# A spacer memset ahead of each indirect gather in `gather_group` on the GpSimd queue, with its own buffer and semaphore

A Trainium2 kernel in raw Bass, reviewed for correctness before it was run.

## The reference

~~~python
import numpy as np
import jax
import jax.numpy as jnp
def _softmax(x, axis=-1):
    return jax.nn.softmax(x, axis=axis)
def _gelu(x):
    return jax.nn.gelu(x, approximate=True)
def _silu(x):
    return jax.nn.silu(x)
def _sigmoid(x):
    return jax.nn.sigmoid(x)
def _layernorm(x, axis=-1, eps=1e-05):
    m = jnp.mean(x, axis=axis, keepdims=True)
    v = jnp.var(x, axis=axis, keepdims=True)
    return (x - m) / jnp.sqrt(v + eps)
def _scatter_add(tgt, idx, src, axis=0):
    return tgt.at[idx].add(src)
def _segment_sum(src, seg, n):
    return jax.ops.segment_sum(src, seg, n)
kernel_name = 'mk_gnn_preln_d1_gnn_r8_d8cb73'
def setup_inputs(seed: int=0):
    np.random.seed(seed)
    _w = jnp.asarray
    def _rec_inputs():
        import jax
        import jax.numpy as jnp
        _gk = jax.random.key(seed)
        x = -0.0001006 + 1 * jax.random.normal(jax.random.fold_in(_gk, 1), (12500, 48), jnp.float32)
        src = jax.random.randint(jax.random.fold_in(_gk, 2), (400000,), 0, 12500, jnp.int32)
        dst = jnp.minimum((12500 * jax.random.uniform(jax.random.fold_in(_gk, 3), (400000,)) ** 2.0).astype(jnp.int32), 99999)
        _o = jnp.argsort(dst, stable=True)
        src = src[_o]
        dst = dst[_o]
        edge_attr_32 = 0.000189758 + 1.00013 * jax.random.normal(jax.random.fold_in(_gk, 11), (400000, 32), jnp.float32)
        return (x, src, dst, edge_attr_32)
    x, src, dst, edge_attr_32 = _rec_inputs()
    def _L0_gnn_setup():
        import jax, jax.numpy as jnp
        import numpy as np
        N_NODES = 12500
        key = jax.random.key(seed)
        k1, k2, k3, k4, k5, k6 = jax.random.split(key, 6)
        node_dim, edge_dim, hidden = (48, 32, 128)
        E = 200000
        x = jax.random.normal(k1, (N_NODES, node_dim), dtype=jnp.float32)
        edge_index = jax.random.randint(k2, (2, E), 0, N_NODES, dtype=jnp.int64)
        edge_attr = jax.random.normal(k3, (E, edge_dim), dtype=jnp.float32)
        in_dim = 2 * node_dim + edge_dim
        s1 = 1.0 / np.sqrt(in_dim)
        s2 = 1.0 / np.sqrt(hidden)
        W1 = jax.random.uniform(k4, (in_dim, hidden), minval=-s1, maxval=s1, dtype=jnp.float32)
        b1 = jax.random.uniform(k5, (hidden,), minval=-s1, maxval=s1, dtype=jnp.float32)
        W2 = jax.random.uniform(k6, (hidden, node_dim), minval=-s2, maxval=s2, dtype=jnp.float32)
        b2 = jnp.zeros((node_dim,), dtype=jnp.float32)
        return {'x': x, 'edge_index': edge_index, 'edge_attr': edge_attr, 'W1': W1, 'b1': b1, 'W2': W2, 'b2': b2}
    _L0_gnn_all = _L0_gnn_setup()
    _L0_gnn_in = {k: v for k, v in _L0_gnn_all.items() if k in ('W1', 'b1', 'W2', 'b2')}
    del _L0_gnn_all
    return {'x': x, 'src': src, 'dst': dst, 'edge_attr_32': edge_attr_32, 'L0_gnn_W1': _L0_gnn_in['W1'], 'L0_gnn_b1': _L0_gnn_in['b1'], 'L0_gnn_W2': _L0_gnn_in['W2'], 'L0_gnn_b2': _L0_gnn_in['b2']}
def reference(x, src, dst, edge_attr_32, L0_gnn_W1, L0_gnn_b1, L0_gnn_W2, L0_gnn_b2):
    import jax
    import jax.numpy as jnp
    def _L0_gnn_ref(x, edge_index, edge_attr, W1, b1, W2, b2):
        import jax, jax.numpy as jnp
        import numpy as np
        N_NODES = 12500
        src, dst = (edge_index[0], edge_index[1])
        x_i = x[dst]
        x_j = x[src]
        tmp = jnp.concatenate([x_i, x_j, edge_attr], axis=1)
        h = jax.nn.relu(tmp @ W1 + b1)
        msg = h @ W2 + b2
        out = jax.ops.segment_sum(msg, dst, num_segments=N_NODES)
        return out
    edge_index = jnp.stack([src, dst])
    h = jnp.maximum(_layernorm(x, axis=-1), 0.0)
    x = x + _L0_gnn_ref(h, edge_index, edge_attr_32, L0_gnn_W1, L0_gnn_b1, L0_gnn_W2, L0_gnn_b2)
    return x
_drawn_inputs = setup_inputs
def setup_inputs(seed=0):
    import zlib
    import numpy as np
    out = dict(_drawn_inputs(seed))
    spreads = {'L0_gnn_b2': (0.0, 0.1)}
    factors = {}
    for name, (base, spread) in spreads.items():
        noise = np.random.default_rng([zlib.crc32(name.encode()), seed]).standard_normal(out[name].shape)
        drawn = base * np.exp(spread * noise) if base else spread * noise
        out[name] = jnp.asarray(drawn.astype(out[name].dtype))
    for name, factor in factors.items():
        out[name] = (out[name] * factor).astype(out[name].dtype)
    return out
~~~

## The kernel before

This version passed the check below.

Parts that the change does not touch are left out, as marked.

~~~python
from contextlib import ExitStack
import concourse.bass as bass
from concourse import mybir
F32 = mybir.dt.float32
I32 = mybir.dt.int32
F32R = mybir.dt.float32r
ALU = mybir.AluOpType
ACT = mybir.ActivationFunctionType
AX = mybir.AxisListType
ds = bass.ds
P = 128
BANK = 512
TILES = 4
SLOTS = 4
WIN = 48
EPS = 1e-5
PAD_NODE = 64
PERIOD = 16
BLOCKS = 9
RUN_PARTS = (6, 5)
RUN_BLOCKS = (5, 4)
PARTS = sum(RUN_PARTS)
LOW_BITS = 12
SPLIT_BITS = 6
WORD_SHIFT = 12
FIELD_SHIFT = 24
FIELD_MARK = 1 << FIELD_SHIFT + SPLIT_BITS - 1
HT_SLOTS = 4
EARLY = 16
EARLY_A = 32
EARLY_B = 8
EARLY_C = 24
FOLD = 4
LEAD = 4
STEP_TILES = (3, 3)
ROUND = len(STEP_TILES)
IDX_SLOTS = 2 * SLOTS
IDX_AHEAD = 3
ROUND_TILES = sum(STEP_TILES)
LEAD_TILES = LEAD // ROUND * ROUND_TILES
GATHER_TILES = PERIOD // ROUND * ROUND_TILES
CYCLE_TILES = GATHER_TILES + TILES
CYCLES = 58
EXTRA = 14
EXTRA_TILES = EXTRA // ROUND * ROUND_TILES
PAD_TILES = 5
COUNT_PIECES = PERIOD
ALL_TILES = EARLY * TILES + LEAD_TILES + CYCLES * CYCLE_TILES - TILES + EXTRA_TILES
def gnn(nc, x_rows, x_main, x_last, x_t, src_t, src_p, dst_t, dst_n, edge_t, w1, b1, w2, b2, out_t):
# ... lines 50 to 72 left out
    e_row = 64
    k_rows = e_row + edge_feat
    h_rows = 2 * feat + 1
    late = 16
    late_groups = late + 2
    front = n_nodes * 95 // 100
    pieces = 5
    front_piece = front // pieces
    gen_cols, gen_k = 500, 5
    rounds = n_nodes // (gen_cols * gen_k)
    assert hidden == P and 0 < last < P and feat == WIN and k_rows <= P
    assert chunks * chunk_tiles == node_tiles and chunk_tiles == 2 * units
    assert n_tiles == ALL_TILES and cycles > EARLY + 5
    assert BLOCKS * PARTS >= node_tiles and RUN_PARTS[0] * words <= BANK and 2 * runs == PERIOD
    assert sum(RUN_BLOCKS) == BLOCKS
    assert PERIOD == 4 * SLOTS and LEAD == SLOTS and early_tiles == EARLY_A + EARLY_B + EARLY_C
    assert rounds * gen_cols * gen_k == n_nodes and front_piece * pieces == front
    a_table = nc.dram_tensor("a_table", [padded, hidden], F32).ap()
    b_table = nc.dram_tensor("b_table", [padded, hidden], F32).ap()
    dst_row = nc.dram_tensor("dst_row", [P, n_tiles], F32).ap()
    key_row = nc.dram_tensor("key_row", [P, p_cols], F32).ap()
    base_row = nc.dram_tensor("base_row", [1, groups], F32).ap()
    ctx = ExitStack()
    with ctx:
        def sb(name, shape, dt=F32):
            return ctx.enter_context(nc.sbuf_tensor(name, shape, dt))
        def sem(name):
            return ctx.enter_context(nc.semaphore(name))
        nodes = sb("nodes", [P, padded])
        src_sb = sb("src_sb", [P, n_tiles], I32)
        dst_sb = sb("dst_sb", [P, n_tiles], I32)
        dst_rel = sb("dst_rel", [P, n_tiles])
        gath = sb("gath", [P, SLOTS, TILES, hidden])
        lhs = sb("lhs", [k_rows, SLOTS, e_cols])
        rhs = sb("rhs", [k_rows, SLOTS, hidden])
        onehot = sb("onehot", [P, IDX_SLOTS, STEP_TILES[0], WIN])
        deg = sb("deg", [WIN, SLOTS])
        deg_diag = sb("deg_diag", [P, 2, FOLD * WIN])
        sums = sb("sums", [P, FOLD * WIN])
        sums_p = sb("sums_p", [P, WIN])
        idx = sb("idx", [P, IDX_SLOTS, STEP_TILES[0]], I32)
        work = sb("work", [P, node_tiles * feat])
        h_tab = sb("h_tab", [P, BLOCKS * PARTS, words], F32R)
        early_c = sb("early_c", [P, EARLY_C, feat])
        early_stat = sb("early_stat", [P, 5, early_tiles])
        p_hot_sb = sb("p_hot", [P, 2 * chunk_tiles * 2 * feat], F32R)
        early_now = sb("early_now", [P, TILES, feat])
        p_h = sb("p_h", [P, TILES, feat])
        rhs_p = sb("rhs_p", [P, hidden])
        p_b2_deg = sb("p_b2_deg", [P, feat])
        p_deg = sb("p_deg", [P, 1])
        key_sb = sb("key_sb", [P, 3, max(p_cols, chunk_tiles * whole // 2)])
        key_iota = sb("key_iota", [P, BLOCKS])
        part_from = sb("part_from", [P, PARTS + 1])
        sq_sb = sb("sq_sb", [P, 16, feat])
        stat = sb("stat", [P, 5, chunk_tiles])
        ident_r = sb("ident_r", [P, P], F32R)
        h_t = sb("h_t", [h_rows, HT_SLOTS, 2 * P], F32R)
        w_raw = sb("w_raw", [h_rows, 2, hidden])
        w_ab = sb("w_ab", [h_rows, 2, 2, hidden], F32R)
        w2_wide = sb("w2_wide", [hidden, P])
        b2_wide = sb("b2_wide", [P, P])
        ident = sb("ident", [P, P])
        ones_col = sb("ones_col", [P, 1])
        iota_gen = sb("iota_gen", [P, gen_cols])
        iota_part = sb("iota_part", [P, 1])
        base_f = sb("base_f", [1, groups])
        base_i = sb("base_i", [1, groups], I32)
        covered = sb("covered", [P, 1])
        counted = sb("counted", [P, COUNT_PIECES])
        flag = sb("flag", [1, 1], I32)
        late_min = sb("late_min", [1, 2])
        settled = sb("settled", [1, 1], I32)
        gen_idx = sb("gen_idx", [P, 2], I32)
        gen_dst = sb("gen_dst", [P, 2])
        gen_rel = sb("gen_rel", [P, gen_k])
        gen_off = sb("gen_off", [P, gen_k])
        gen_msg = sb("gen_msg", [P, feat])
        w2_sb, b2_bc = w2_wide[:, 0:feat], b2_wide[:, 0:feat]
        out_sb = nodes[0:feat, 0:n_nodes]
        half_stage = chunk_tiles * 2 * hidden
        ab_stage = nodes[:, 0:2 * half_stage].rearrange("p (b j t h) -> p b j t h", b=2, j=chunk_tiles, t=2)
        win_at = 2 * half_stage
        slot_cols = [STEP_TILES[u % ROUND] * P for u in range(SLOTS)]
        slot_at = [win_at + sum(slot_cols[0:u]) for u in range(SLOTS)]
        dst_bc = [nodes[e_row:e_row + WIN, slot_at[u]:slot_at[u] + slot_cols[u]] for u in range(SLOTS)]
        first_at = win_at + sum(slot_cols)
        first_node = nodes[e_row:e_row + WIN, first_at:first_at + groups]
        bc_at = first_at + groups
        base_bc = nodes[:, bc_at:bc_at + groups]
        early_at = bc_at + groups
        early_a = nodes[:, early_at:early_at + EARLY_A * feat].rearrange("p (t f) -> p t f", f=feat)
        gath_cols = gath[:].rearrange("p s t h -> p (s t h)")
        early_b = gath_cols[:, SLOTS * e_cols - EARLY_B * feat:SLOTS * e_cols].rearrange("p (t f) -> p t f", f=feat)
        assert EARLY_B * feat <= e_cols
        pack_low = (key_sb[:, 0:2, :].rearrange("p a c -> p (a c)")[:, 0:chunk_tiles * whole],
                    onehot[:].rearrange("p s t w -> p (s t w)")[:, 0:chunk_tiles * whole])
        spread_i = sq_sb[:].rearrange("p t f -> p (t f)")[:, 0:chunk_tiles * whole].rearrange(
            "p (j w) -> p j w", w=whole).bitcast(I32)
        h_pair = p_hot_sb[:].rearrange("p (b j f) -> p b j f", b=2, j=chunk_tiles)
        early_h = dst_sb[:, 0:early_tiles * feat].bitcast(F32).rearrange("p (t f) -> p t f", f=feat)
        early_parts = ((early_b, 0, EARLY_B), (early_a[:, 0:16, :], EARLY_B, 16), (early_a[:, 16:32, :], EARLY_B + 16, 16),
                       (early_c[:, 0:12, :], EARLY_B + EARLY_A, 12), (early_c[:, 12:24, :], EARLY_B + EARLY_A + 12, 12))
        held = EARLY_B + EARLY_A + 12
        p_dst_bc = nodes[e_row:e_row + WIN, 0:e_cols]
        dst_nat = dst_rel[:]
        gen_oh = h_tab[:].rearrange("p q f -> p (q f)")[:, 0:gen_k * gen_cols].rearrange("p (k c) -> p k c", k=gen_k)
        x_sb = work[:].rearrange("p (j f) -> p j f", f=feat)
        x_sb_i = x_sb.bitcast(I32)
        at = 0
        def part(cols):
            nonlocal at
            at += cols
            assert at <= node_tiles * feat
            return work[:, at - cols:at]
        p_hot = p_hot_sb[:, 0:2 * BLOCKS * P].rearrange("p (b i e) -> p b i e", b=2, i=BLOCKS)
        p_key = part(e_cols)
        assert e_cols <= chunk_tiles * feat
        p_sel = part(2 * PARTS * words).rearrange("p (b w j) -> p b w j", b=2, j=PARTS)
        p_words = part(TILES * words).rearrange("p (t w) -> p t w", t=TILES)
        p_words_i = p_words.bitcast(I32)
        p_low = part(TILES * whole).rearrange("p (t w) -> p t w", t=TILES).bitcast(I32)
        p_bits = part(TILES * whole).rearrange("p (t w) -> p t w", t=TILES).bitcast(I32)
        p_h_i = p_h[:].bitcast(I32)
        p_above = part((PARTS + 1) * TILES).rearrange("p (j t) -> p j t", t=TILES)
        p_mask = part(PARTS * TILES).rearrange("p (j t) -> p j t", t=TILES)
        p_lhs = part(e_cols)
        p_r = part(e_cols).rearrange("p (t h) -> p t h", t=TILES)
        p_onehot = part(TILES * WIN).rearrange("p (t w) -> p t w", t=TILES)
        inside = sq_sb[:].rearrange("p t f -> p (t f)").rearrange("p (b c) -> p b c", b=2)
        gen_z = gath[:, 0, 0, :]
        gen_b = gath[:, 1, 0, :]
        gen_a = gath[:, 2, 0, :]
        gen_zt = gath[:, 3, 0, :]
        ps = ctx.enter_context(nc.psum_tensor("ps", [P, 8, BANK], F32))
        ps_ab = ps[:, 0:4, :].rearrange("p s (j w) -> p s j w", j=2)
        ps_ht = ps[0:2 * feat, 4:6, 0:2 * P]
        ps_z = ps[:, 0:2, :]
        ps_sum = ps[:, 2, 0:FOLD * WIN]
        ps_out = ps[:, 3, 0:FOLD * WIN]
        ps_end = ps[:, 5, 0:FOLD * WIN]
        ps_sum_p = ps[:, 2, FOLD * WIN:(FOLD + 1) * WIN]
        ps_out_p = ps[0:feat, 3, FOLD * WIN:(FOLD + 1) * WIN]
        ps_cov = ps[0:1, 4, 0:1]
        ps_run = ps[:, 4:6, 0:RUN_PARTS[0] * words]
        ps_p = ps[:, 6, :]
        iota_ps = ps[:, 7, 0:WIN]
        key_iota_ps = ps[:, 7, WIN:WIN + BLOCKS]
        stores = ((0, 3), (3, 7))
        store_of = [k for k, (u0, u1) in enumerate(stores) for _ in range(u0, u1)]
        x_first, x_second, x_rest = sem("x_first"), sem("x_second"), sem("x_rest")
        x_tail, xt_in, pads_zero = sem("x_tail"), sem("xt_in"), sem("pads_zero")
        w_in, we_in, w2_in = sem("w_in"), sem("we_in"), sem("w2_in")
        dst_in, dst_nat_in, src_in = sem("dst_in"), sem("dst_nat_in"), sem("src_in")
        dst_float, dst_row_stored = sem("dst_float"), sem("dst_row_stored")
        tail_zero, ident_zero, ident_ready = sem("tail_zero"), sem("ident_zero"), sem("ident_ready")
        ones_ready, iota_ready, iota_copied = sem("ones_ready"), sem("iota_ready"), sem("iota_copied")
        base_step, base_ready, base_stored, base_spread = sem("base_step"), sem("base_ready"), sem("base_stored"), sem("base_spread")
        rel_ready, wide_ready = sem("rel_ready"), sem("wide_ready")
        first_ready, inside_step = sem("first_ready"), sem("inside_step")
        cov_summed, flag_ready = sem("cov_summed"), sem("flag_ready")
        settled_step, settled_ready = sem("settled_step"), sem("settled_ready")
        stat_step, var_ready, std_ready, rstd_ready = sem("stat_step"), sem("var_ready"), sem("std_ready"), sem("rstd_ready")
        h_ready, h_turned, ht_ready = sem("h_ready"), sem("h_turned"), sem("ht_ready")
        prod_ready, ab_ready = sem("prod_ready"), sem("ab_ready")
        b_stored = [[sem(f"b_stored{k}_{b}") for b in range(2)] for k in range(len(stores))]
        a_stored = [[sem(f"a_stored{k}_{b}") for b in range(2)] for k in range(len(stores))]
        idx_ready, hot_ready, hott_ready = sem("idx_ready"), sem("hot_ready"), sem("hott_ready")
        gathered = [sem(f"gathered{u}") for u in range(SLOTS)]
        loaded = [sem(f"loaded{u}") for u in range(SLOTS)]
        dst_loaded = [sem(f"dst_loaded{u}") for u in range(SLOTS)]
        z_lead, z_added, r_ready = sem("z_lead"), sem("z_added"), sem("r_ready")
        summed, sums_copied, b2_ready = sem("summed"), sem("sums_copied"), sem("b2_ready")
        end_folded, out_added = sem("end_folded"), sem("out_added")
        out_stored = sem("out_stored")
        g_idx_in, g_e_in, g_gathered = sem("g_idx_in"), sem("g_e_in"), sem("g_gathered")
        g_z, g_step, g_r, g_turned, g_rt = sem("g_z"), sem("g_step"), sem("g_r"), sem("g_turned"), sem("g_rt")
        g_prod, g_msg, g_hot, g_sum, g_acc = sem("g_prod"), sem("g_msg"), sem("g_hot"), sem("g_sum"), sem("g_acc")
        key_step, key_stored = sem("key_step"), sem("key_stored")
        hi_ready, lo_ready, wide_zero, w_hi_ready, w_lo_ready = sem("hi_ready"), sem("lo_ready"), sem("wide_zero"), sem("w_hi_ready"), sem("w_lo_ready")
        p_key_in, p_loaded, p_dst_in = sem("p_key_in"), sem("p_loaded"), sem("p_dst_in")
        p_hot_ready, p_above_ready, p_mask_ready = sem("p_hot_ready"), sem("p_above_ready"), sem("p_mask_ready")
        p_picked, p_h_ready, p_lhs_ready = sem("p_picked"), sem("p_h_ready"), sem("p_lhs_ready")
        p_dst_hot, p_dst_hot_t, p_r_ready = sem("p_dst_hot"), sem("p_dst_hot_t"), sem("p_r_ready")
        p_b2_ready, p_copied = sem("p_b2_ready"), sem("p_copied")
        p_out_added = sem("p_out_added")
        early_in, early_step, early_var = sem("early_in"), sem("early_step"), sem("early_var")
        early_rows = [sem(f"early_rows{q}") for q in range(5)]
        early_std, early_rstd, early_ready = sem("early_std"), sem("early_rstd"), sem("early_ready")
        early_kept = sem("early_kept")
        pack_step, packed, words_kept = sem("pack_step"), sem("packed"), sem("words_kept")
        ident_copied = sem("ident_copied")
        unpack_step, p_unpacked = sem("unpack_step"), sem("p_unpacked")
        waited = sem("waited")
        a_rows = a_table.rearrange("(j p) h -> p j h", p=P)
        b_rows = b_table.rearrange("(j p) h -> p j h", p=P)
        dst_flat = dst_row.rearrange("p t -> (p t)").unsqueeze(0)
        key_flat = key_row.rearrange("p t -> (p t)").unsqueeze(0)
        def group_of(k, it):
            if k < LEAD:
                return EARLY + k
            k -= LEAD
            c = min(k // PERIOD, cycles - 1)
            return EARLY + LEAD + c * (PERIOD + 1) + k - c * PERIOD + it * (PERIOD + 1)
        def step_tiles(k):
            return STEP_TILES[k % ROUND]
        def within(k):
            return k // ROUND * ROUND_TILES + sum(STEP_TILES[0:k % ROUND])
        def tile_of(k, it):
            if k < LEAD:
                return early_tiles + within(k)
            k -= LEAD
            c = min(k // PERIOD, cycles - 1)
            return early_tiles + LEAD_TILES + c * CYCLE_TILES + within(k - c * PERIOD) + it * CYCLE_TILES
        def p_tile(c, it):
            return early_tiles + LEAD_TILES + GATHER_TILES + (c + it) * CYCLE_TILES
        kinds = 2 + 3 * ROUND
        def by_kind(rows):
            a, b = early_tiles, early_tiles + LEAD_TILES
            c = b + (cycles - 1) * CYCLE_TILES
            early = rows[:, 0:a].rearrange("p (g t) -> p g t", t=TILES)
            lead = rows[:, a:b].rearrange("p (j t) -> p j t", t=ROUND_TILES)
            whole = rows[:, b:c].rearrange("p (c t) -> p c t", t=CYCLE_TILES)
            steps = whole[:, :, 0:GATHER_TILES].rearrange("p c (j t) -> p c j t", t=ROUND_TILES)
            last = rows[:, c:c + GATHER_TILES + EXTRA_TILES].rearrange("p (j t) -> p j t", t=ROUND_TILES)
            ends = [(sum(STEP_TILES[0:h]), sum(STEP_TILES[0:h + 1])) for h in range(ROUND)]
            return ([early, whole[:, :, GATHER_TILES:]] + [lead[:, :, t0:t1] for t0, t1 in ends]
                    + [steps[:, :, :, t0:t1] for t0, t1 in ends] + [last[:, :, t0:t1] for t0, t1 in ends])
        def bases_by_kind(row):
            a, b = EARLY, EARLY + LEAD
            c = b + (cycles - 1) * (PERIOD + 1)
            lead = row[:, a:b].rearrange("p (j h) -> p j h", h=ROUND)
            whole = row[:, b:c].rearrange("p (c g) -> p c g", g=PERIOD + 1)
            steps = whole[:, :, 0:PERIOD].rearrange("p c (j h) -> p c j h", h=ROUND)
            last = row[:, c:groups].rearrange("p (j h) -> p j h", h=ROUND)
            return ([row[:, 0:a], whole[:, :, PERIOD]] + [lead[:, :, h] for h in range(ROUND)]
                    + [steps[:, :, :, h] for h in range(ROUND)] + [last[:, :, h] for h in range(ROUND)])
        def fills(k, it):
            return k // SLOTS + 1 + PERIOD // SLOTS * it
        def p_group(c, it):
            return EARLY + LEAD + PERIOD + (c + it) * (PERIOD + 1)
        def place_p(c, it):
            return 2 * c + 1 + 2 * it if c < EARLY else c + EARLY + it
        def place_e(c, it):
            return 2 * c + 2 * it
        def step_summed(c, j, it):
            return (c + it) * PERIOD + j + LEAD - 2
        def z_summed(k, it):
            return it * PERIOD + k - 1
        def fold_summed(k, it):
            return it * PERIOD + k // FOLD * FOLD + FOLD + 1
        block = ctx.enter_context(nc.Block())
        @block.sync
        def _(sp):
            sp.dma_start(x_sb[:, 0:chunk_tiles, :], x_main[:, 0:chunk_tiles, :]).then_inc(x_first, 16)
            sp.dma_start(x_sb[:, chunk_tiles:2 * chunk_tiles, :], x_main[:, chunk_tiles:2 * chunk_tiles, :]
                         ).then_inc(x_second, 16)
            sp.dma_start(x_sb[:, 2 * chunk_tiles:full, :], x_main[:, 2 * chunk_tiles:full, :]).then_inc(x_rest, 16)
            sp.wait_ge(pads_zero, 1)
            for r in (0, feat):
                sp.dma_start(w_raw[r:r + feat, 0, :], w1[0:feat, :]).then_inc(w_in, 16)
                sp.dma_start(w_raw[r:r + feat, 1, :], w1[feat:2 * feat, :]).then_inc(w_in, 16)
            sp.dma_start(w_raw[2 * feat:h_rows, 0, :], b1).then_inc(w_in, 16)
# ... lines 336 to 437 left out
                sp.dma_start(out_sb[:, b * half_stage:(b + 1) * half_stage], x_t[:, b * half_stage:(b + 1) * half_stage]
                             ).then_inc(xt_in, 16)
            sp.wait_ge(words_kept, chunks)
            cycle(0, 0, first=True)
            cycle(1, 0)
            with sp.Fori(0, EARLY - 2) as it:
                cycle(2, it)
            cycle(EARLY, 0)
            cycle(EARLY + 1, 0)
            with sp.Fori(0, cycles - 4 - EARLY) as it:
                cycle(EARLY + 2, it)
            cycle(cycles - 2, 0, more=False)
            cycle(cycles - 1, 0, final=True, more=False)
            sp.wait_ge(flag_ready, 1)
            outside = sp.value_load(flag[0:1, 0:1], min_val=0, max_val=n_edges)
            with sp.If(outside > 0):
                sp.wait_ge(out_added, fetched)
                sp.wait_ge(p_out_added, items + EARLY)
                def load_tile(t):
                    sp.dma_start(gen_idx[:, 0:1], src_t[:, ds(t, 1)], allow_slow_non_contiguous=True).then_inc(g_idx_in, 16)
                    sp.dma_start(gen_idx[:, 1:2], dst_t[:, ds(t, 1)], allow_slow_non_contiguous=True).then_inc(g_idx_in, 16)
                    sp.dma_start(lhs[e_row:k_rows, 1, 0:P], edge_t[:, ds(t * P, P)]).then_inc(g_e_in, 16)
                load_tile(0)
                with sp.Fori(1, true_tiles) as t:
                    sp.wait_ge(g_acc, t * rounds)
                    sp.sem_inc(waited)
                    load_tile(t)
                sp.wait_ge(g_acc, true_tiles * rounds)
            with sp.Else():
                sp.wait_ge(out_added, fetched)
                sp.wait_ge(p_out_added, items + EARLY)
            sp.dma_start(out_t[:, front:n_nodes], out_sb[:, front:n_nodes]).then_inc(out_stored, 16)
            front_settled = sp.value_load(settled[0:1, 0:1], min_val=0, max_val=1)
            with sp.If(front_settled < 1):
                for k in range(pieces):
                    part = slice(k * front_piece, (k + 1) * front_piece)
                    sp.dma_start(out_t[:, part], out_sb[:, part]).then_inc(out_stored, 16)
            with sp.Else():
                sp.nop()
            sp.wait_ge(out_stored, 16 * (pieces + 1))
        @block.gpsimd
        def _(pool):
            nc.gpsimd.memset(x_sb[:, full, :], 0.0).then_inc(tail_zero, 1)
            nc.gpsimd.memset(ident[:], 0.0).then_inc(ident_zero, 1)
            pool.wait_ge(ident_zero, 1)
            nc.gpsimd.affine_select(out=ident[:], in_=ident[:], compare_op=ALU.not_equal, fill=1.0, base=0,
                                    pattern=[[-1, P]], channel_multiplier=1).then_inc(ident_ready, 1)
            nc.gpsimd.memset(ones_col[:], 1.0).then_inc(ones_ready, 1)
            nc.gpsimd.iota(iota_gen[:, 0:WIN], [[1, WIN]], base=0, channel_multiplier=0,
                           allow_small_or_imprecise_dtypes=True).then_inc(iota_ready, 1)
            nc.gpsimd.iota(iota_part[:], [[0, 1]], base=0, channel_multiplier=1,
                           allow_small_or_imprecise_dtypes=True).then_inc(iota_ready, 1)
            nc.gpsimd.iota(key_iota[:], [[P, BLOCKS]], base=0, channel_multiplier=1,
                           allow_small_or_imprecise_dtypes=True).then_inc(iota_ready, 1)
            nc.gpsimd.iota(part_from[:], [[span, PARTS + 1]], base=0, channel_multiplier=0,
                           allow_small_or_imprecise_dtypes=True).then_inc(iota_ready, 1)
            pool.wait_ge(early_in, 16)
            for q, (rows, first, count) in enumerate(early_parts):
                for t in range(count):
                    pool.indirect_dma_start(rows[:, t, :], None, x_rows, bass.IndirectOffsetOnAxis(
                        ap=src_sb[:, first + t:first + t + 1], axis=0)).then_inc(early_rows[q], 16)
            for k in range(len(stores)):
                pool.wait_ge(b_stored[k][0], 16 * ((chunks + 1) // 2))
                pool.wait_ge(b_stored[k][1], 16 * (chunks // 2))
            def gather_group(k, it):
                s, u, v = it * PERIOD + k, k % SLOTS, k % IDX_SLOTS
                pool.wait_ge(idx_ready, s + 1)
                if k >= SLOTS:
                    pool.wait_ge(summed, s - SLOTS + 1)
                pool.sem_inc(waited)
                for t in range(step_tiles(k)):
                    pool.indirect_dma_start(
                        gath[:, u, t, :], None, b_table,
                        bass.IndirectOffsetOnAxis(ap=idx[:, v, t:t + 1], axis=0)).then_inc(gathered[u], 16)
            for k in range(LEAD):
                if k == SLOTS - 1:
                    pool.wait_ge(early_ready, 1)
                gather_group(k, 0)
            with pool.Fori(0, cycles) as it:
                for k in range(LEAD, LEAD + PERIOD):
                    gather_group(k, it)
            for k in range(fetched - EXTRA, fetched):
                gather_group(k, 0)
            nc.gpsimd.iota(iota_gen[:, WIN:gen_cols], [[1, gen_cols - WIN]], base=WIN, channel_multiplier=0,
                           allow_small_or_imprecise_dtypes=True).then_inc(iota_ready, 1)
            nc.gpsimd.iota(gen_off[:], [[gen_cols, gen_k]], base=0, channel_multiplier=0,
                           allow_small_or_imprecise_dtypes=True).then_inc(iota_ready, 1)
            pool.wait_ge(flag_ready, 1)
            outside = pool.value_load(flag[0:1, 0:1], min_val=0, max_val=n_edges)
            with pool.If(outside > 0):
                pool.wait_ge(summed, fetched)
                with pool.Fori(0, true_tiles) as t:
                    pool.wait_ge(g_idx_in, 32 * (t + 1))
                    pool.sem_inc(waited)
                    pool.indirect_dma_start(gen_b, None, b_table, bass.IndirectOffsetOnAxis(
                        ap=gen_idx[:, 0:1], axis=0)).then_inc(g_gathered, 16)
                    pool.indirect_dma_start(gen_a, None, a_table, bass.IndirectOffsetOnAxis(
                        ap=gen_idx[:, 1:2], axis=0)).then_inc(g_gathered, 16)
            with pool.Else():
                pool.nop()
        @block.scalar
        def _(act):
            def root(c):
                act.wait_ge(var_ready, c + 1)
                nc.scalar.activation(stat[:, 3, :], stat[:, 2, :], ACT.Sqrt).then_inc(std_ready, 1)
            def keep_hi(c):
                act.wait_ge(h_ready, c + 1)
                if c >= 2:
                    act.wait_ge(h_turned, (c - 1) * units)
                nc.scalar.copy(h_pair[:, c % 2, :, 0:feat], x_sb[:, c * chunk_tiles:(c + 1) * chunk_tiles, :]).then_inc(hi_ready, 1)
            def keep_words(c):
                part = slice(c * chunk_tiles, (c + 1) * chunk_tiles)
                act.wait_ge(packed, c + 1)
                nc.scalar.copy(h_tab[:, part, 0:feat], x_sb[:, part, :])
                nc.scalar.copy(h_tab[:, part, feat:words], pack_low[c % 2].rearrange("p (j w) -> p j w", w=whole)
                               ).then_inc(words_kept, 1)
            def take_ht(n):
                act.wait_ge(h_turned, n + 1)
                if n >= HT_SLOTS:
                    act.wait_ge(prod_ready, n - HT_SLOTS + 1)
                nc.scalar.copy(h_t[0:2 * feat, n % HT_SLOTS, :], ps_ht[:, n % 2, :]).then_inc(ht_ready, 1)
            def take_ab(c, u):
                act.wait_ge(prod_ready, c * units + u + 1)
                if c >= 2:
                    act.wait_ge(b_stored[store_of[u]][c % 2], 16 * (c // 2))
                    act.wait_ge(a_stored[store_of[u]][c % 2], 16 * (c // 2))
                nc.scalar.copy(ab_stage[:, c % 2, 2 * u:2 * u + 2, :, :].rearrange("p j t h -> p j (t h)"),
                               ps_ab[:, (c * units + u) % 4, :, :]).then_inc(ab_ready, 1)
            act.dma_start(src_sb[:, 0:early_tiles], src_t[:, 0:early_tiles]).then_inc(early_in, 16)
            act.wait_ge(ident_ready, 1)
            nc.scalar.copy(ident_r[:], ident[:]).then_inc(ident_copied, 1)
            root(0)
            act.wait_ge(w_in, 80)
            nc.scalar.copy(w_ab[:, 0, :, :], w_raw[:]).then_inc(w_hi_ready, 1)
            keep_hi(0)
            take_ht(0)
            for c in range(chunks):
                for u in range(units):
                    if u == 1 and c + 1 < chunks:
                        root(c + 1)
                    if u == 3 and c + 1 < chunks:
# ... lines 579 to 600 left out
            def take_idx(k, it):
                s, u, n = it * PERIOD + k, k % IDX_SLOTS, step_tiles(k)
                if k >= IDX_SLOTS:
                    act.wait_ge(summed, s - IDX_SLOTS + 1)
                nc.scalar.copy(idx[:, u, 0:n], src_sb[:, ds(tile_of(k, it), n)]).then_inc(idx_ready, 1)
            def weigh_b2(k, it):
                s, u = it * PERIOD + k, k % SLOTS
                act.wait_ge(hott_ready, s + 1)
                if k >= 2 * FOLD:
                    act.wait_ge(summed, fold_summed(k - 2 * FOLD, it))
                act.sem_inc(waited)
                c0 = k % FOLD * WIN
                nc.scalar.activation(deg_diag[0:WIN, k // FOLD % 2, c0:c0 + WIN], ident[0:WIN, 0:WIN], ACT.Copy,
# ... lines 614 to 625 left out
            def pick(r, c, it):
# ... lines 627 to 629 left out
                if q == 0 and (t >= 2 or c):
                    act.wait_ge(p_h_ready, n * TILES + t - 1)
                act.sem_inc(waited)
                for j in range(RUN_PARTS[q]):
                    at_j = RUN_PARTS[0] * q + j
# ... lines 635 to 721 left out
        def _(dve):
# ... lines 723 to 745 left out
            def write_h(c):
                dve.wait_ge(rstd_ready, c + 1)
                nc.vector.scalar_tensor_tensor(
                    x_sb[:, c * chunk_tiles:(c + 1) * chunk_tiles, :], x_sb[:, c * chunk_tiles:(c + 1) * chunk_tiles, :], 0.0,
                    stat[:, 4, :].unsqueeze(2).to_broadcast([P, chunk_tiles, feat]),
                    ALU.max, ALU.mult).then_inc(h_ready, 1)
            def split_lo(c):
                dve.wait_ge(hi_ready, c + 1)
# ... lines 754 to 880 left out
            def write_early():
# ... lines 882 to 885 left out
                for rows, first, count in ((early_b, 0, EARLY_B), (early_a, EARLY_B, EARLY_A),
                                           (early_c[:, 0:12, :], EARLY_B + EARLY_A, 12)):
                    part = slice(first, first + count)
                    nc.vector.scalar_tensor_tensor(early_h[:, part, :], rows, 0.0,
                                                   early_stat[:, 4, part].unsqueeze(2).to_broadcast([P, count, feat]),
                                                   ALU.max, ALU.mult).then_inc(early_ready, 1)
            def write_last_early():
                rows, first, count = early_parts[4]
# ... lines 894 to 897 left out
                nc.vector.scalar_tensor_tensor(early_h[:, part, :], rows, 0.0,
                                               early_stat[:, 4, part].unsqueeze(2).to_broadcast([P, count, feat]),
                                               ALU.max, ALU.mult).then_inc(early_ready, 1)
            def make_hot(k, it):
                s, u, n = it * PERIOD + k, k % IDX_SLOTS, step_tiles(k)
                if k >= IDX_SLOTS:
                    dve.wait_ge(summed, s - IDX_SLOTS + 1)
                nc.vector.tensor_tensor(
                    onehot[:, u, 0:n, :], iota_ps.unsqueeze(1).to_broadcast([P, n, WIN]),
# ... lines 907 to 1109 left out
            with dve.If(outside > 0):
                dve.wait_ge(iota_ready, 6)
                with dve.Fori(0, true_tiles) as t:
# ... lines 1113 to 1133 left out
                    dve.wait_ge(g_step, 6 * t + 6)
                    dve.sem_inc(waited)
                    with dve.Fori(0, rounds) as r:
                        k = t * rounds + r
# ... lines 1138 to 1150 left out
        def _(pe):
# ... lines 1152 to 1194 left out
            def make_sums(k, it):
                s, u = it * PERIOD + k, k % SLOTS
                pe.wait_ge(r_ready, s + 1)
                for t in range(step_tiles(k)):
                    mm = nc.tensor.matmul(ps_sum[:, k % FOLD * WIN:(k % FOLD + 1) * WIN], gath[:, u, t, :], onehot[:, k % IDX_SLOTS, t, :],
                                          start=(t == 0), stop=(t == step_tiles(k) - 1))
                mm.then_inc(summed, 1)
# ... lines 1202 to 1219 left out
            def turn_p(c, it):
                pe.wait_ge(p_unpacked, 2 * (c + it + 1))
                pe.sem_inc(waited)
                for t in range(TILES):
                    nc.tensor.transpose(ps_p[0:feat, t * P:(t + 1) * P], p_h[:, t, :], ident[:])
            def turn_e(c, it):
                pe.wait_ge(early_kept, c + it + 1)
                pe.sem_inc(waited)
                for t in range(TILES):
                    nc.tensor.transpose(ps_p[0:feat, t * P:(t + 1) * P], early_now[:, t, :], ident[:])
# ... lines 1230 to 1304 left out
            with pe.If(outside > 0):
                pe.wait_ge(out_added, fetched)
                pe.wait_ge(p_out_added, items + EARLY)
                with pe.Fori(0, true_tiles) as t:
                    pe.wait_ge(g_e_in, 16 * (t + 1))
                    pe.sem_inc(waited)
                    nc.tensor.matmul(ps[:, 0, 0:hidden], lhs[e_row:k_rows, 1, 0:P], rhs[e_row:k_rows, 0, :],
                                     start=True, stop=True).then_inc(g_z, 1)
# ... lines 1313 to 1316 left out
                    pe.wait_ge(g_msg, t + 1)
                    pe.sem_inc(waited)
                    with pe.Fori(0, rounds) as r:
                        pe.wait_ge(g_hot, t * rounds + r + 1)
# ... lines 1321 to 1326 left out
_INS = ["x_rows", "x_main", "x_last", "x_t", "src_t", "src_p", "dst_t", "dst_n", "edge_t", "w1", "b1", "w2", "b2"]
# ... lines 1328 to 1342 left out
def kernel(x, src, dst, edge_attr_32, L0_gnn_W1, L0_gnn_b1, L0_gnn_W2, L0_gnn_b2):
# ... lines 1344 to 1349 left out
    for name, a in zip(_INS, given):
        arrays[f"in_{name}"] = a
        args.append(nc.dram_tensor(f"in_{name}", a.shape, mybir.dt.from_np(a.dtype), kind="ExternalInput").ap())
    out = nc.dram_tensor("out_t", given[3].shape, F32, kind="ExternalOutput").ap()
# ... lines 1354 to 1357 left out
~~~

## The change

The change puts a one-column GpSimd memset in front of every indirect row gather of `b_table` in `gather_group`, so that the gathers of a step are not issued back to back. The memsets go to a small rotating buffer `spacer` with one column per tile in each of `IDX_SLOTS` slots, and each counts on a new semaphore `spaced`. Before a slot is written again, the GpSimd queue waits on `spaced` until the memsets of the slot's earlier use have completed. The gathered data and all other ordering stay as they were.

~~~diff
--- before.py
+++ after.py
@@ -138,8 +138,9 @@
         iota_part = sb("iota_part", [P, 1])
         base_f = sb("base_f", [1, groups])
         base_i = sb("base_i", [1, groups], I32)
         covered = sb("covered", [P, 1])
+        spacer = sb("spacer", [P, IDX_SLOTS, STEP_TILES[0]])
         counted = sb("counted", [P, COUNT_PIECES])
         flag = sb("flag", [1, 1], I32)
         late_min = sb("late_min", [1, 2])
         settled = sb("settled", [1, 1], I32)
@@ -262,9 +263,9 @@
         early_kept = sem("early_kept")
         pack_step, packed, words_kept = sem("pack_step"), sem("packed"), sem("words_kept")
         ident_copied = sem("ident_copied")
         unpack_step, p_unpacked = sem("unpack_step"), sem("p_unpacked")
-        waited = sem("waited")
+        waited, spaced = sem("waited"), sem("spaced")
         a_rows = a_table.rearrange("(j p) h -> p j h", p=P)
         b_rows = b_table.rearrange("(j p) h -> p j h", p=P)
         dst_flat = dst_row.rearrange("p t -> (p t)").unsqueeze(0)
         key_flat = key_row.rearrange("p t -> (p t)").unsqueeze(0)
@@ -503,10 +504,12 @@
                 s, u, v = it * PERIOD + k, k % SLOTS, k % IDX_SLOTS
                 pool.wait_ge(idx_ready, s + 1)
                 if k >= SLOTS:
                     pool.wait_ge(summed, s - SLOTS + 1)
+                    pool.wait_ge(spaced, STEP_TILES[0] * (it * PERIOD + max(k - IDX_SLOTS + 1, 1)))
                 pool.sem_inc(waited)
                 for t in range(step_tiles(k)):
+                    nc.gpsimd.memset(spacer[:, v, t:t + 1], 0.0).then_inc(spaced, 1)
                     pool.indirect_dma_start(
                         gath[:, u, t, :], None, b_table,
                         bass.IndirectOffsetOnAxis(ap=idx[:, v, t:t + 1], axis=0)).then_inc(gathered[u], 16)
             for k in range(LEAD):
~~~

## The check

The check is the build for the chip, then a run in the instruction-level simulator with its race detector on. The run must end, and the outputs must be finite and agree with the reference within bounds. The ways it can end:

A. it passes
B. a data race: two accesses to the same memory (SBUF, PSUM or DRAM) that nothing orders, a PSUM bank conflict among them
C. a semaphore race: a wait that different increments can meet, or an increment or clear that is not ordered with a wait and can change what the wait sees
D. deadlock or hang: instructions wait on each other for ever, whether the build finds the cycle, the simulator stops, or the run times out
E. NaN or inf turns up in an output or on the way
F. wrong values: finite, but they differ from the reference by more than the check allows
G. a read of memory that was never written or still holds another tile's data, or an access out of bounds
H. the build refuses the kernel: no space, an operand or instruction that the hardware rules do not allow, or a check of the builder such as low-precision accumulation
I. the chip stops the program with an error

## The review, before the run

**Slot reuse in `spacer`.** GpSimd alone writes it, through `nc.gpsimd.memset(spacer[:, v, t:t + 1], 0.0)`, and nothing reads it. The only hazard is write after write, between step s and step s-8, since `v = k % IDX_SLOTS` and a trip of 16 steps keeps s and k equal modulo 8. The Trainium skill's GPSIMD reference says program order alone does not keep the Q7 cores in step, so a wait is a sound choice. Within a step the three columns are distinct.

**Count of `spaced`.** `STEP_TILES = (3, 3)`, so every step adds exactly 3 and steps 0..s leave 3(s+1). The wait is `STEP_TILES[0] * (it * PERIOD + max(k - IDX_SLOTS + 1, 1))`.
- For k >= 8 this is 3(s-7), which means steps 0..s-8 are done. That is exactly the slot's earlier user.
- For k = 4..7 at it = 0 the slots are fresh. The wait is 3, already issued by step 0.
- For k = 4..7 at it >= 1 the earlier user is step 16·it+k-8, which needs at most 3·16·it. The wait asks for 3(16·it+1), which is stronger. It is still met by step 16·it, issued before step 16·it+4.
- Steps 0..3 have no wait and use slots 0..3 for the first time.
- The closing 14 steps run with it = 0 and k = 932..945. They wait for 3(k-7); at k = 932 that is 2775, covering step 924 on slot 4.

**Trips.** The lead does 4 steps, the loop 58·16 = 928 and the tail 14, which makes 946 steps and a final `spaced` of 2838. `fetched` is set in lines not shown, but `ALL_TILES` = 3130 agrees: 64 early, 228 in the p groups and 946·3 = 2838 gathered.

**Deadlock.** The new wait depends only on earlier memsets of the same queue, and those depend on nothing later. No cycle with `summed` or `idx_ready` is added.

**Semaphore race.** Only GpSimd increments `spaced`, once per memset, and only GpSimd waits on it. Later memsets may be in flight at a wait, but they sit in the same FIFO queue, so they cannot count ahead of older ones. This is unlike several DMAs sharing one count. No clear is involved. The detector's view of in-order GpSimd completion is the one assumption here.

**Existing buffers.** `gath[:, u, t, :]` is still guarded by `pool.wait_ge(summed, s - SLOTS + 1)`, and `idx` by `idx_ready` and the wait in `take_idx`. The `early_b` alias in `gath` keeps its `early_ready` wait at k = 3. `gathered[u]` gets the same increments.

**Loop expressions.** An integer times a sum in the loop variable already occurs in `32 * (t + 1)`, and `fills` multiplies `it` too. The new wait stands before `pool.sem_inc(waited)`, like the others. It adds 12 distinct values to the loop body.

**SBUF.** `spacer` costs 8·3·4 = 96 bytes per partition. The listed tensors, with `nodes` at 12544 columns, `h_tab` near 99·80 words and `groups` = 1019, come to about 208.7 kB. The Trainium skill's SBUF page leaves about 208 KiB (213 kB) usable, so roughly 4 kB remains. The sizes of `words` and `p_cols` are inferred, because their lines are not shown.

**Semaphore budget.** Counting the declarations gives 127 before and 128 now, against 256 on the core. The builder's own share is not shown. Together with SBUF space, this is the place that deserves the least trust.

**Operands and numerics.** A [128, 1] fp32 memset in SBUF is legal on GpSimd, which is kept away from PSUM only. The gathered values do not depend on it, so no result changes and no NaN can enter. The 2838 extra memsets cost GpSimd time but do not alter any order.

Chances: A 0.88, B 0.02, C 0.03, D 0.02, E 0.00, F 0.01, G 0.00, H 0.04, I 0.00.

Forecast: A

## The result

The version passed the check. It also gave the right result on a Trainium2 chip.

## An earlier try

An earlier version of this change failed with a data race:

~~~text
RaceCondition: Single-core race (core 0)
WRITE(spacer) without proper synchronization with prior op WRITE(spacer) which is Pool instruction #150, but this WRITE is only synchronized with Pool instructions through #148.
Prior Instruction I-3951 :  PL Memset out=[dt.float32@spacer_set+12:[[24, 128], [1, 1]]] mode=Const constant=0  update:S[spaced]++1
Current Instruction I-3794 :  PL Memset out=[dt.float32@spacer_set+12:[[24, 128], [1, 1]]] mode=Const constant=0  update:S[spaced]++1
~~~

From that version to this one:

~~~diff
--- before.py
+++ after.py
@@ -499,20 +499,19 @@
                         ap=src_sb[:, first + t:first + t + 1], axis=0)).then_inc(early_rows[q], 16)
             for k in range(len(stores)):
                 pool.wait_ge(b_stored[k][0], 16 * ((chunks + 1) // 2))
                 pool.wait_ge(b_stored[k][1], 16 * (chunks // 2))
             def gather_group(k, it):
                 s, u, v = it * PERIOD + k, k % SLOTS, k % IDX_SLOTS
                 pool.wait_ge(idx_ready, s + 1)
                 if k >= SLOTS:
                     pool.wait_ge(summed, s - SLOTS + 1)
-                if k >= IDX_SLOTS:
-                    pool.wait_ge(spaced, STEP_TILES[0] * (s - IDX_SLOTS + 1))
+                    pool.wait_ge(spaced, STEP_TILES[0] * (it * PERIOD + max(k - IDX_SLOTS + 1, 1)))
                 pool.sem_inc(waited)
                 for t in range(step_tiles(k)):
                     nc.gpsimd.memset(spacer[:, v, t:t + 1], 0.0).then_inc(spaced, 1)
                     pool.indirect_dma_start(
                         gath[:, u, t, :], None, b_table,
                         bass.IndirectOffsetOnAxis(ap=idx[:, v, t:t + 1], axis=0)).then_inc(gathered[u], 16)
             for k in range(LEAD):
                 if k == SLOTS - 1:
                     pool.wait_ge(early_ready, 1)
~~~

## Which parts matter

Each of these was run through the same check:

- the change without its part at lines 507 to 509 (from `pool.sem_inc(waited)`) of the kernel before: passed the check

## Why

The two risky places are the reuse of `spacer` slots and the count on `spaced`. GpSimd alone writes `spacer`, through `nc.gpsimd.memset(spacer[:, v, t:t + 1], 0.0)`, and nothing reads it. The only hazard is one memset writing over another memset's slot.

The slot is `k % IDX_SLOTS`, so step s = 16·it + k, from s = 8 on, writes the columns that step s − 8 wrote. `STEP_TILES` is (3, 3), so steps 0 to n leave 3(n + 1) on `spaced`. Step s therefore needs 3(s − 7). The line that supplies this is `pool.wait_ge(spaced, STEP_TILES[0] * (it * PERIOD + max(k - IDX_SLOTS + 1, 1)))`:

- For k ≥ 8 the wait is exactly 3(s − 7).
- For k = 4 to 7 it is 3(16·it + 1). The largest need, at k = 7, is 3·16·it. Before k = 4 the queue has already issued 3(16·it + 4) memsets, so the wait can always be met.
- Steps 0 to 3 write slots 0 to 3 for the first time and need no wait.

The small slip that breaks this is in the earlier try, which waited only under `if k >= IDX_SLOTS:`. In straight code k below 8 does mean a fresh slot. Here k runs from 4 to 19 in every trip of the loop, so k = 4 to 7 are fresh only in trip 0.

In trip 1, k = 4 is step 20 and reuses slot 4 from step 12. The last wait before it, at step 19, was 3·12 = 36, which covers steps 0 to 11. Step 12's first memset is the 37th, so nothing ordered it before the write at step 20.

The report fits. `spacer_set+12` with a row step of 24, read in elements, is slot 4, column 0. The prior write is `I-3951` and the later one `I-3794`; a prior instruction with the higher number fits a conflict carried round the loop, k = 12 of one trip against k = 4 of the next. The only code difference between that try and this version is the wait, so these two runs pin the cause.

The `max(..., 1)` keeps the threshold positive in trip 0, where the plain expression gives 3·(4 − 7) = −9 at k = 4. How the builder treats a negative threshold was not run.

The run without the part at lines 507 to 509 also passed. The memset and its wait must have gone together there: the line range covers both insertion points, and with nothing adding to `spaced` a first wait for 3 could never be met. The memsets are therefore not needed for the right result. The gathers stay ordered by `idx_ready` and `pool.wait_ge(summed, s - SLOTS + 1)`, as before.

The 96 bytes per partition of `spacer` and the one extra semaphore fit, since the build succeeded. No run shown removes the k ≥ 8 waits alone, and none shows whether the memsets change the timing.

## On a chip

The chip run gave the right result, but it says little about the slot order: by the code every memset of `spacer` writes 0.0 and nothing reads `spacer`, so a missed order there could hardly reach an output. Whether the memsets space the gathers in time, or help at all, rests on nothing shown.

## The review in hindsight

The forecast of A was right. The deciding step was to treat k = 4 to 7 separately for later trips: "For k = 4..7 at it >= 1 the earlier user is step 16·it+k-8, which needs at most 3·16·it." That is the case the earlier try left without a wait, and the review closed it with numbers before seeing that try. Its check that the stronger threshold is already issued before step 16·it + 4 also closed the hang.

On the semaphore race the review left one assumption open, "The detector's view of in-order GpSimd completion". The pass settles it for this check: the detector accepted counted waits on a queue that had already issued later memsets.

The space and semaphore budgets were named as least trusted, with some sizes inferred from lines not shown. Both fitted. No real flaw in the reasoning stands out.

## What to carry to other kernels

When a slot guard is written as "skip the wait for the first N uses", check that the tested index counts uses over the whole run and not only within one trip of a loop. Work out, for the first steps of trip 1, which step wrote the slot last and what the newest wait has covered. A write over a write on one engine can need that wait too: here the race detector refused two GpSimd memsets to the same slot, although nothing reads them.
